# A change to a kernel

A Trainium2 kernel in Tile for eight cores. Each change is traced through the code before it is run; then its result is given, and at the end why.

## The inputs

From the reference program:

~~~python
kernel_name = 'mk_conv_attn_hybrid_d2_conv_nhwc384_r4_f24f1f'
~~~

The reference program's inputs, by name, type and shape, before any split over the cores:

~~~text
x: bfloat16 [32, 16, 16, 96]
L0_conv_w_qkv: bfloat16 [96, 288]
L0_conv_b_qkv: bfloat16 [288]
L0_conv_w_proj: bfloat16 [96, 96]
L0_conv_b_proj: bfloat16 [96]
L1_attn_qkv_w: bfloat16 [96, 288]
L1_attn_qkv_b: bfloat16 [288]
L1_attn_proj_w: bfloat16 [96, 96]
L1_attn_proj_b: bfloat16 [96]
L1_attn_lambda_k1: bfloat16 [12, 8]
L1_attn_lambda_v1: bfloat16 [12, 8]
L1_attn_lambda_k2: bfloat16 [12, 8]
L1_attn_lambda_v2: bfloat16 [12, 8]
L1_ffn_gate_w: bfloat16 [96, 4]
L1_ffn_gate_b: bfloat16 [4]
L1_ffn_w1: bfloat16 [4, 96, 384]
L1_ffn_b1: bfloat16 [4, 384]
L1_ffn_w2: bfloat16 [4, 384, 96]
L1_ffn_b2: bfloat16 [4, 96]
~~~

## The kernel

This version passes the check below.

~~~python
import math
from contextlib import ExitStack
import numpy as np
import ml_dtypes
import concourse.bass as bass
import concourse.tile as tile
from concourse import mybir
from concourse.libnrt import ArmIdentity
from concourse.kernels.custom_comms.operand import get_peer_info
F32 = mybir.dt.float32
BF16 = mybir.dt.bfloat16
I32 = mybir.dt.int32
AF = mybir.ActivationFunctionType
OP = mybir.AluOpType
AX = mybir.AxisListType
PSUM = bass.MemoryType.PSUM
C = 96
NH = 12
HD = 8
NE = 4
HID = 384
SCALE = HD ** -0.5
LAMBDA_INIT = 0.8 - 0.6 * math.exp(-0.3 * (2 - 1))
_PA = {ArmIdentity(k, n=128).logical: ArmIdentity(k, n=128).pa for k in range(128)}
NCH = 2
T = 512
WARM = (0, 0, 0)
LIMIT = 1e30
ONE2 = 1.0019378662109375
def input_shard_spec():
    return {"x": (("core_a", "core_b", "hbm"), None, None, None)}
def _consts():
    f = np.zeros((128, 96 * 3 + 4 + 24), np.float32)
    i = np.arange(96)
    same = (i[:, None] // HD) == (i[None, :] // HD)
    d = (i[:, None] % HD).astype(np.float64) - (i[None, :] % HD)
    f[:96, 0:96] = np.where(same, np.exp(-(d ** 2) / (2 * 0.5 ** 2)), 0.0)
    f[:96, 96:192] = same
    f[:96, 192:288] = np.where((i[:, None] // 3) == (i[None, :] // 3), -1.0 / 768.0, 0.0)
    for hh in range(4):
        f[:96, 288 + hh] = ((i // HD) % 4) == hh
    f[:24, 292:316] = -np.eye(24)
    b = np.zeros((128, 128 * 3 + 2), np.float32)
    b[:, 0:128] = np.eye(128)
    for im in range(2):
        for w in range(2):
            for r in range(8):
                for u in range(2):
                    for hh in range(2):
                        p = ((im * 16 + w * 8 + r) * 2 + u) * 2 + hh
                        q = ((im * 2 + w) * 2 + u) * 16 + r * 2 + hh
                        b[p, 128 + q] = 1.0
    for w in range(2):
        for j in range(4):
            for rh in range(16):
                b[w * 64 + j * 16 + rh, 256 + j * 32 + w * 16 + rh] = 1.0
    b[0:64, 384] = 1.0
    b[64:128, 385] = 1.0
    return f, b.astype(ml_dtypes.bfloat16)
def kernel(tc, ins, outs):
    nc = tc.nc
    out = outs[0]
    fc_np, bc_np = _consts()
    fc_d = nc.inline_tensor(fc_np, name="fconst")
    bc_d = nc.inline_tensor(bc_np, name="bconst")
    with ExitStack() as es:
        cst = es.enter_context(tc.tile_pool(name="cst", bufs=1))
        wk = es.enter_context(tc.tile_pool(name="wk", bufs=1))
        x_tm = [wk.tile([128, 4, C], BF16, name=f"x_tm{c}") for c in range(NCH)]
        xv = ins["x"].rearrange("(c i) h (w j) d -> c (i h w) (j d)", c=NCH, j=4)
        nc.sync.dma_start(out=x_tm[0][:].rearrange("p j c -> p (j c)"), in_=xv[0])
        nc.scalar.dma_start(out=x_tm[1][:].rearrange("p j c -> p (j c)"), in_=xv[1])
        bc = cst.tile([128, 386], BF16, name="bc")
        nc.sync.dma_start(out=bc[:], in_=bc_d[:, :])
        ident, permx, permo, ind = bc[:, 0:128], bc[:, 128:256], bc[:, 256:384], bc[:, 384:386]
        fc = cst.tile([128, 316], F32, name="fc")
        nc.scalar.dma_start(out=fc[:], in_=fc_d[:, :])
        gmask, bones, ggrp = fc[0:96, 0:96], fc[0:96, 96:192], fc[0:96, 192:288]
        hmask, selm = fc[0:96, 288:292], fc[0:24, 292:316]
        nc.scalar.preload_act_table_set("natural_log_exp_and_others")
        wq0 = cst.tile([96, 288], BF16, name="wq0")
        nc.sync.dma_start(out=wq0[:], in_=ins["L0_conv_w_qkv"][:, :])
        ws = [cst.tile([97, 2, 288], BF16, name=f"ws{c}") for c in range(NCH)]
        for c in range(NCH):
            nc.gpsimd.dma_start(out=ws[c][96:97], in_=ins["L0_conv_b_qkv"][None, None, :].broadcast_to([1, 2, 288]))
        wp0 = cst.tile([97, 96], BF16, name="wp0")
        nc.sync.dma_start(out=wp0[0:96, :], in_=ins["L0_conv_w_proj"][:, :])
        nc.sync.dma_start(out=wp0[96:97, :], in_=ins["L0_conv_b_proj"][None, :])
        lqkv = cst.tile([97, 288], BF16, name="lqkv")
        nc.sync.dma_start(out=lqkv[0:96, :], in_=ins["L1_attn_qkv_w"][:, :])
        nc.sync.dma_start(out=lqkv[96:97, :], in_=ins["L1_attn_qkv_b"][None, :])
        lam = cst.tile([96, 4], BF16, name="lam")
        wp1 = cst.tile([96, 96], BF16, name="wp1")
        t1 = [cst.tile([97, 2, 96], BF16, name=f"t1{c}") for c in range(NCH)]
        gw = cst.tile([97, NE], BF16, name="gw")
        w1 = cst.tile([97, NE, HID], BF16, name="w1")
        w2 = cst.tile([128, NE * 3, C], BF16, name="w2")
        b2blk = cst.tile([16, 4, C], BF16, name="b2blk")
        eps = cst.tile([128, 1], F32, name="eps")
        ones = cst.tile([128, 64], BF16, name="ones")
        vflat = [wk.tile([128, 4 * NH * 18], BF16, name=f"vbd{c}") for c in range(NCH)]
        vbd = [t[:].rearrange("p (g h u e) -> p g h u e", g=4, h=NH, u=2) for t in vflat]
        xn = [wk.tile([97, T], BF16, name=f"xn{c}") for c in range(NCH)]
        oT = [wk.tile([97, 4, 128], BF16, name=f"oT{c}") for c in range(NCH)]
        xaT = [wk.tile([97, 4, 128], BF16, name=f"xaT{c}") for c in range(NCH)]
        xfT = [wk.tile([97, 4, 128], BF16, name=f"xfT{c}") for c in range(NCH)]
        qa = [wk.tile([97, 4, 128], BF16, name=f"qa{c}") for c in range(NCH)]
        nc.vector.memset(eps[:], 1e-5)
        ebase = cst.tile([128, 4, NE], F32, name="ebase")
        nc.vector.memset(ebase[:], math.e)
        wtile = cst.tile([128, 256], BF16, name="wtile")
        nc.vector.memset(wtile[:].bitcast(F32), ONE2)
        def one_row(eng, t):
            eng.memset(t.bitcast(F32), ONE2)
        one_row(nc.vector, ones[:])
        for c in range(NCH):
            one_row(nc.vector, xn[c][96:97, :])
        for c in range(NCH):
            nc.vector.memset(vflat[c][:].bitcast(F32), 0.0)
            for u in range(2):
                nc.vector.memset(vbd[c][u * 64:(u + 1) * 64, :, :, u, 8:9], 1.0)
        for t in (oT[0], xaT[0], oT[1], xaT[1], qa[0], qa[1], xfT[0], xfT[1]):
            one_row(nc.gpsimd, t[96:97].rearrange("p j t -> p (j t)"))
        for k, nme in enumerate(("k1", "v1", "k2", "v2")):
            nc.sync.dma_start(out=lam[:, k:k + 1], in_=ins["L1_attn_lambda_" + nme].rearrange("h (d o) -> (h d) o", o=1))
        nc.sync.dma_start(out=wp1[:], in_=ins["L1_attn_proj_w"][:, :])
        for c in range(NCH):
            nc.gpsimd.dma_start(out=t1[c][96:97], in_=ins["L1_attn_proj_b"][None, None, :].broadcast_to([1, 2, 96]))
        nc.sync.dma_start(out=gw[0:96, :], in_=ins["L1_ffn_gate_w"][:, :])
        nc.sync.dma_start(out=gw[96:97, :], in_=ins["L1_ffn_gate_b"][None, :])
        nc.sync.dma_start(out=w1[0:96, :, :], in_=ins["L1_ffn_w1"].rearrange("e d h -> d e h"))
        nc.gpsimd.dma_start(out=w1[96:97, :, :], in_=ins["L1_ffn_b1"][None, :, :])
        nc.gpsimd.dma_start(out=w2[:], in_=ins["L1_ffn_w2"].rearrange("e h d -> (e h) d").rearrange("(n p) d -> p n d", p=128))
        nc.gpsimd.memset(b2blk[:], 0.0)
        for j in range(4):
            nc.gpsimd.dma_start(out=b2blk[j * 4:(j + 1) * 4, j, :], in_=ins["L1_ffn_b2"][:, :])
        gm = cst.tile([96, 96], F32, name="gm")
        rcs = [wk.tile([128, NH, 2], F32, name=f"rcs{k}") for k in range(4)]
        x2s = [wk.tile([128, 4, C], F32, name=f"x2_{c}") for c in range(NCH)]
        qT = [wk.tile([96, T], BF16, name=f"qT{c}") for c in range(NCH)]
        kT = [wk.tile([96, T], BF16, name=f"kT{c}") for c in range(NCH)]
        qx = [wk.tile([96, 4, T], BF16, name=f"qx{c}") for c in range(NCH)]
        sc = [wk.tile([128, 4, NE], F32, name=f"sc{c}") for c in range(NCH)]
        ge = [wk.tile([128, 4, NE], F32, name=f"ge{c}") for c in range(NCH)]
        gates = [wk.tile([128, 4, NE], F32, name=f"gt{c}") for c in range(NCH)]
        def setup(mm):
            lprod = cst.tile([96, 2], F32, name="lprod")
            nc.gpsimd.tensor_tensor(out=lprod[:], in0=lam[:, 0:4:2], in1=lam[:, 1:4:2], op=OP.mult)
            ps = mm()
            nc.tensor.matmul(ps[0:96, 0:2], lhsT=bones, rhs=lprod[:], start=True, stop=True)
            lexp = cst.tile([96, 2], F32, name="lexp")
            nc.scalar.activation(lexp[:], ps[0:96, 0:2], AF.Exp)
            lsc = cst.tile([96, 1], F32, name="lsc")
            nc.gpsimd.tensor_tensor(out=lsc[:], in0=lexp[:, 0:1], in1=lexp[:, 1:2], op=OP.subtract)
            nc.gpsimd.tensor_scalar(out=lsc[:], in0=lsc[:], scalar1=-SCALE, scalar2=SCALE * (1.0 - LAMBDA_INIT), op0=OP.mult, op1=OP.add)
            nc.gpsimd.tensor_scalar(out=gm[:], in0=gmask, scalar1=lsc[:, 0:1], scalar2=None, op0=OP.mult)
        def layernorm(xp, c, nm, xT, mm, sl):
            st = wk.tile([128, 4, 6], F32, name=f"{nm}st{c}{sl}")
            mv = wk.tile([128, 4, 2], F32, name=f"{nm}mv{c}{sl}")
            src = [xp[j // 2][:, (j % 2) * 96:(j % 2 + 1) * 96] for j in range(4)]
            for j in range(4):
                nc.vector.bn_stats(st[:, j, :], src[j])
            for j in range(4):
                nc.vector.bn_aggr(mv[:, j, :], st[:, j, :])
            yield
            rs = wk.tile([128, 4], F32, name=f"{nm}rs{c}{sl}")
            nc.scalar.activation(rs[:], mv[:, :, 1], AF.Ln, bias=eps[:, 0:1])
            nc.scalar.activation(rs[:], rs[:], AF.Exp, scale=-0.5)
            yield
            nb = wk.tile([128, 2], F32, name=f"{nm}nb{c}{sl}")
            nc.vector.scalar_tensor_tensor(out=nb[:], in0=mv[:, 2:4, 0], scalar=-1.0, in1=rs[:, 2:4], op0=OP.mult, op1=OP.mult)
            xh = [wk.tile([128, C], BF16, name=f"{nm}xh{c}{j}{sl}") for j in range(4)]
            pt = [mm(BF16) for _ in range(2)]
            for j in (0, 2, 1, 3):
                if j < 2:
                    nc.vector.tensor_scalar(out=xh[j][:], in0=src[j], scalar1=mv[:, j, 0:1], scalar2=rs[:, j:j + 1],
                                            op0=OP.subtract, op1=OP.mult)
                else:
                    nc.scalar.activation(xh[j][:], src[j], AF.Identity, bias=nb[:, j - 2:j - 1], scale=rs[:, j:j + 1])
            for j in range(4):
                nc.tensor.transpose(pt[j // 2][0:96, (j % 2) * 128:(j % 2 + 1) * 128], xh[j][:], ident)
            yield
            for half in range(2):
                o_ = xT[0:96, half * 2:half * 2 + 2, :].rearrange("p j t -> p (j t)")
                if half == 0:
                    nc.vector.tensor_copy(out=o_, in_=pt[half][0:96, 0:256])
                else:
                    nc.scalar.copy(out=o_, in_=pt[half][0:96, 0:256])
            yield
        def prep(c, mm):
            x = x_tm[c]
            xsq = wk.tile([128, 4, C], BF16, name=f"xsq{c}")
            nc.scalar.activation(xsq[:], x[:], AF.Square)
            pst = mm()
            for j in range(4):
                nc.tensor.matmul(pst[0:96, 0:2], lhsT=x[:, j, :], rhs=ind, start=(j == 0), stop=(j == 3))
            for j in range(4):
                nc.tensor.matmul(pst[0:96, 2:4], lhsT=xsq[:, j, :], rhs=ind, start=(j == 0), stop=(j == 3))
            sst = wk.tile([96, 4], F32, name=f"sst{c}")
            nc.vector.tensor_copy(out=sst[:], in_=pst[0:96, 0:4])
            yield
            pt = mm(BF16)
            for j in range(4):
                nc.tensor.transpose(pt[0:96, j * 128:(j + 1) * 128], x[:, j, :], permx)
            yield
            pg = pst[0:96, 8:12]
            nc.tensor.matmul(pg, lhsT=ggrp, rhs=sst[:], start=True, stop=True)
            gg = wk.tile([96, 4], F32, name=f"gg{c}")
            nc.vector.tensor_copy(out=gg[:], in_=pg)
            msq = wk.tile([96, 2], F32, name=f"msq{c}")
            nc.vector.tensor_tensor(out=msq[:], in0=gg[:, 0:2], in1=gg[:, 0:2], op=OP.mult)
            gv = wk.tile([96, 2], F32, name=f"gv{c}")
            nc.vector.scalar_tensor_tensor(out=gv[:], in0=gg[:, 2:4], scalar=-1.0, in1=msq[:], op0=OP.mult, op1=OP.subtract)
            nc.vector.tensor_scalar(out=gv[:], in0=gv[:], scalar1=0.0, scalar2=1e-5, op0=OP.max, op1=OP.add)
            yield
            grs = wk.tile([96, 2], F32, name=f"grs{c}")
            ptv = pt[0:96, 0:512].rearrange("q (j i v h) -> q i v j h", j=4, i=2, v=4)
            xo = [xn[c][0:96, i * 256:(i + 1) * 256].rearrange("q (v j h) -> q v j h", v=4, j=4) for i in range(2)]
            nc.scalar.activation(xo[0], ptv[:, 0], AF.Identity, bias=gg[:, 0:1])
            nc.scalar.activation(grs[:], gv[:], AF.Ln)
            nc.scalar.activation(grs[:], grs[:], AF.Exp, scale=-0.5)
            nc.scalar.activation(xo[1], ptv[:, 1], AF.Identity, bias=gg[:, 1:2])
            yield
            for i in range(2):
                nc.vector.tensor_scalar(out=ws[c][0:96, i, :], in0=wq0[:], scalar1=grs[:, i:i + 1], scalar2=None, op0=OP.mult)
            yield
            pq, pk, pv = mm(), mm(), mm()
            for i in range(2):
                nc.tensor.matmul(pq[0:96, i * 256:(i + 1) * 256], lhsT=ws[c][:, i, 0:96], rhs=xn[c][:, i * 256:(i + 1) * 256], start=True, stop=True)
            for i in range(2):
                nc.tensor.matmul(pk[0:96, i * 256:(i + 1) * 256], lhsT=ws[c][:, i, 96:192], rhs=xn[c][:, i * 256:(i + 1) * 256], start=True, stop=True)
            for i in range(2):
                for w in range(2):
                    nc.tensor.matmul(pv[:, (i * 2 + w) * 96:(i * 2 + w + 1) * 96], lhsT=xn[c][:, i * 256 + w * 128:i * 256 + (w + 1) * 128],
                                     rhs=ws[c][:, i, 192:288], start=True, stop=True)
            yield
            nc.scalar.activation(qT[c][:], pq[0:96, :], AF.Copy, scale=SCALE)
            nc.scalar.copy(out=kT[c][:], in_=pk[0:96, :])
            yield
            for hh in range(4):
                nc.vector.tensor_scalar(out=qx[c][:, hh, :], in0=qT[c][:], scalar1=hmask[:, hh:hh + 1], scalar2=None, op0=OP.mult)
            yield
            for u in range(2):
                o_ = vbd[c][u * 64:(u + 1) * 64, :, :, u, 0:8]
                i_ = pv[u * 64:(u + 1) * 64, 0:384].rearrange("p (g h d) -> p g h d", g=4, h=NH)
                nc.vector.tensor_copy(out=o_, in_=i_)
            yield
        def win(i, fn):
            for w in range(2):
                for u in range(2):
                    fn(u, w, i * 256 + (w * 2 + u) * 64)
        def rowmax(c, i, mm):
            kx = wk.tile([96, 4, 256], BF16, name=f"kx{c}{i}")
            for hh in range(4):
                nc.vector.tensor_scalar(out=kx[:, hh, :], in0=kT[c][:, i * 256:(i + 1) * 256], scalar1=hmask[:, hh:hh + 1], scalar2=None, op0=OP.mult)
            mrow = wk.tile([24, 24, 128], BF16, name=f"mrow{c}{i}")
            mx = wk.tile([128, 3, 8], BF16, name=f"mx{c}{i}")
            for g in range(3):
                s = mm()
                win(i, lambda u, w, t0: nc.tensor.matmul(
                    s[u * 64:(u + 1) * 64, w * 256:(w + 1) * 256], lhsT=qT[c][g * 32:(g + 1) * 32, t0:t0 + 64],
                    rhs=kx[g * 32:(g + 1) * 32, :, t0 - i * 256:t0 - i * 256 + 64], start=True, stop=True))
                nc.vector.tensor_reduce(mx[:, g, :], s[:].rearrange("p (h s) -> p h s", s=64), axis=AX.X, op=OP.max)
            pm = mm(BF16)
            nc.tensor.transpose(pm[0:24, 0:128], mx[:].rearrange("p g h -> p (g h)"), ident)
            mT = wk.tile([24, 128], BF16, name=f"mT{c}{i}")
            nc.vector.tensor_copy(out=mT[:], in_=pm[0:24, 0:128])
            for k in range(24):
                nc.vector.tensor_scalar(out=mrow[:, k, :], in0=mT[:], scalar1=selm[:, k:k + 1], scalar2=None, op0=OP.mult)
            return mrow
        def scores(c, i, mm, sl=""):
            mrow = rowmax(c, i, mm) if sl else None
            p = wk.tile([128, 3, 2, 4, 64], BF16, name=f"p{c}{i}{sl}")
            for g in range(3):
                s = mm()
                win(i, lambda u, w, t0: nc.tensor.matmul(
                    s[u * 64:(u + 1) * 64, w * 256:(w + 1) * 256], lhsT=kT[c][g * 32:(g + 1) * 32, t0:t0 + 64],
                    rhs=qx[c][g * 32:(g + 1) * 32, :, t0:t0 + 64], start=True, stop=not sl))
                if sl:
                    for u in range(2):
                        nc.tensor.matmul(s[u * 64:(u + 1) * 64, :], lhsT=ones[0:24, 0:64],
                                         rhs=mrow[:, g * 8:(g + 1) * 8, u * 64:(u + 1) * 64], start=False, stop=True)
                nc.scalar.activation(p[:, g].rearrange("p w h t -> p (w h t)"), s[:], AF.Exp)
            return p
        def values(c, i, p, mm, sl=""):
            po = mm()
            for h in range(NH):
                for w in range(2):
                    nc.tensor.matmul(po[w * 64:(w + 1) * 64, h * 18:h * 18 + 18], lhsT=p[:, h // 4, w, h % 4, :],
                                     rhs=vbd[c][:, i * 2 + w, h, :, :], start=True, stop=True)
            pov = po[:, 0:216].rearrange("p (h u e) -> p h u e", u=2, e=9)
            rc = rcs[c * 2 + i]
            nc.vector.reciprocal(rc[:], pov[:, :, :, 8])
            o = [wk.tile([128, C], BF16, name=f"o{c}{i}{u}{sl}") for u in range(2)]
            for u in range(2):
                nc.vector.tensor_tensor(out=o[u][:].rearrange("p (h d) -> p h d", d=8), in0=pov[:, :, u, 0:8],
                                        in1=rc[:, :, u:u + 1].broadcast_to([128, NH, 8]), op=OP.mult)
            yield
            pt = mm(BF16)
            for u in range(2):
                nc.tensor.transpose(pt[0:96, u * 128:(u + 1) * 128], o[u][:], permo)
            o_ = oT[c][0:96, :, i * 64:(i + 1) * 64].rearrange("q j (r u h) -> q j r u h", u=2, h=2)
            i_ = pt[0:96, 0:256].rearrange("q (u j r h) -> q j r u h", u=2, j=4, h=2)
            nc.vector.tensor_copy(out=o_, in_=i_)
            yield
        def tail(c, mm, sl=""):
            x = x_tm[c]
            def proj(ps, stop):
                for half in range(2):
                    nc.tensor.matmul(ps[half][:, 0:192], lhsT=ident, rhs=x[:, half * 2:half * 2 + 2, :].rearrange("p j c -> p (j c)"), start=True, stop=False)
                    for jj in range(2):
                        nc.tensor.matmul(ps[half][:, jj * 96:(jj + 1) * 96], lhsT=oT[c][:, half * 2 + jj, :], rhs=wp0[:], start=False, stop=stop and jj == 1)
            px1 = [mm(), mm()]
            proj(px1, True)
            xT = xaT[c]
            yield from layernorm(px1, c, "a", xT, mm, sl)
            fk = wk.tile([128, 4, 192], BF16, name=f"fk{c}{sl}")
            pkv = [mm() for _ in range(2)]
            ex = [wk.tile([128, 384], BF16, name=f"ex{c}{half}{sl}") for half in range(2)]
            for half in range(2):
                for jj in range(2):
                    nc.tensor.matmul(pkv[half][:, jj * 192:(jj + 1) * 192], lhsT=xT[:, half * 2 + jj, :], rhs=lqkv[:, 96:288], start=True, stop=True)
                nc.scalar.activation(ex[half][:], pkv[half][:, 0:384], AF.Exp)
            pq = mm()
            nc.tensor.matmul(pq[0:96, :], lhsT=lqkv[:, 0:96], rhs=xT[:].rearrange("p j t -> p (j t)"), start=True, stop=True)
            yield
            for half in range(2):
                nc.vector.tensor_scalar(out=ex[half][:], in0=ex[half][:], scalar1=1.0, scalar2=None, op0=OP.min)
                nc.vector.scalar_tensor_tensor(out=fk[:, half * 2:half * 2 + 2, :].rearrange("p j n -> p (j n)"), in0=pkv[half][:, 0:384],
                                               scalar=0.0, in1=ex[half][:], op0=OP.max, op1=OP.add)
            nc.scalar.copy(out=qa[c][0:96].rearrange("p j t -> p (j t)"), in_=pq[0:96, :])
            px2 = [mm(), mm()]
            proj(px2, False)
            yield
            ag = wk.tile([96, 2, 96], BF16, name=f"ag{c}{sl}")
            pa = [mm() for _ in range(2)]
            for i in range(2):
                for j in range(4):
                    nc.tensor.matmul(pa[i][0:96, 0:96], lhsT=fk[i * 64:(i + 1) * 64, j, 96:192], rhs=fk[i * 64:(i + 1) * 64, j, 0:96],
                                     start=(j == 0), stop=(j == 3))
                nc.vector.tensor_tensor(out=ag[:, i, :], in0=pa[i][0:96, 0:96], in1=gm[:], op=OP.mult)
            yield
            pt1 = mm()
            for i in range(2):
                nc.tensor.matmul(pt1[0:96, i * 96:(i + 1) * 96], lhsT=ag[:, i, :], rhs=wp1[:], start=True, stop=True)
            nc.scalar.copy(out=t1[c][0:96].rearrange("p i n -> p (i n)"), in_=pt1[0:96, 0:192])
            yield
            for j in range(4):
                for i in range(2):
                    nc.tensor.matmul(px2[j // 2][i * 64:(i + 1) * 64, (j % 2) * 96:(j % 2 + 1) * 96], lhsT=qa[c][:, j, i * 64:(i + 1) * 64],
                                     rhs=t1[c][:, i, :], start=False, stop=(j % 2 == 1))
            yield from layernorm(px2, c, "f", xfT[c], mm, sl)
            for half in range(2):
                x2h = x2s[c][:, half * 2:half * 2 + 2, :].rearrange("p j c -> p (j c)")
                if c == 0:
                    nc.scalar.copy(out=x2h, in_=px2[half][:, 0:192])
                else:
                    nc.vector.tensor_copy(out=x2h, in_=px2[half][:, 0:192])
            if c == NCH - 1:
                nc.scalar.preload_act_table_set("gelu_and_others")
            pgt = mm()
            for j in range(4):
                nc.tensor.matmul(pgt[:, j * 4:(j + 1) * 4], lhsT=xfT[c][:, j, :], rhs=gw[:], start=True, stop=True)
            s_, g_ = sc[c], ge[c]
            pg_ = pgt[:, 0:16].rearrange("p (j e) -> p j e", e=NE)
            mx = wk.tile([128, 4, 1], F32, name=f"mxg{c}{sl}")
            nc.vector.tensor_reduce(mx[:], pg_, axis=AX.X, op=OP.max)
            nc.vector.tensor_tensor(out=s_[:], in0=pg_, in1=mx[:].broadcast_to([128, 4, NE]), op=OP.subtract)
            if c == 0:
                nc.scalar.activation(g_[:], s_[:], AF.Exp)
            else:
                nc.gpsimd.tensor_tensor(out=g_[:], in0=ebase[:], in1=s_[:], op=OP.pow)
            yield
        def gate(c, ytile):
            s_, g_ = sc[c], ge[c]
            rank = wk.tile([128, 4, 4], F32, name=f"rank{c}")
            cmp = wk.tile([128, 4, 4, 4], F32, name=f"cmp{c}")
            nc.gpsimd.memset(cmp[:], 0.0)
            for e in range(NE):
                if e > 0:
                    nc.vector.tensor_tensor(out=cmp[:, :, e, 0:e], in0=s_[:, :, 0:e], in1=s_[:, :, e:e + 1].broadcast_to([128, 4, e]), op=OP.is_ge)
                if e < NE - 1:
                    nc.vector.tensor_tensor(out=cmp[:, :, e, e + 1:4], in0=s_[:, :, e + 1:4], in1=s_[:, :, e:e + 1].broadcast_to([128, 4, 3 - e]), op=OP.is_gt)
            nc.vector.tensor_reduce(rank[:], cmp[:], axis=AX.X, op=OP.add)
            gk = wk.tile([128, 4, 4], F32, name=f"gk{c}")
            nc.vector.scalar_tensor_tensor(out=gk[:], in0=rank[:], scalar=2.0, in1=g_[:], op0=OP.is_lt, op1=OP.mult)
            zs = wk.tile([128, 4, 2], F32, name=f"zs{c}")
            nc.vector.tensor_reduce(zs[:, :, 0:1], g_[:], axis=AX.X, op=OP.add)
            nc.vector.tensor_reduce(zs[:, :, 1:2], gk[:], axis=AX.X, op=OP.add)
            den = wk.tile([128, 4, 1], F32, name=f"den{c}")
            nc.vector.scalar_tensor_tensor(out=den[:, :, 0], in0=zs[:, :, 0], scalar=1e-9, in1=zs[:, :, 1], op0=OP.mult, op1=OP.add)
            nc.vector.reciprocal(den[:], den[:])
            nc.vector.tensor_tensor(out=gates[c][:], in0=gk[:], in1=den[:].broadcast_to([128, 4, 4]), op=OP.mult)
            gb = wk.tile([128, 16], BF16, name=f"gb{c}")
            nc.gpsimd.tensor_copy(out=gb[:], in_=gates[c][:].rearrange("p j e -> p (j e)"))
            pgT = ytile(BF16)
            nc.tensor.transpose(pgT[0:16, 0:128], gb[:], ident)
            gT = wk.tile([16, 128], BF16, name=f"gT{c}")
            nc.vector.tensor_copy(out=gT[:], in_=pgT[0:16, 0:128])
            pgb = ytile(F32)
            nc.tensor.matmul(pgb[:, 0:384], lhsT=gT[:], rhs=b2blk[:].rearrange("p j c -> p (j c)"), start=True, stop=True)
            x2 = x2s[c][:].rearrange("p j c -> p (j c)")
            nc.vector.tensor_tensor(out=x2, in0=pgb[:, 0:384], in1=x2, op=OP.add)
        def pools(st, sl=""):
            sm = st.enter_context(tc.tile_pool(name=f"m{sl}", bufs=7, space=PSUM, reuse_waits="tile"))
            def mm(dt=F32):
                return sm.tile([128, 512 if dt == F32 else 1024], dt, name=f"mm{sl}")
            return mm
        ORDERED = {mybir.EngineType.PE, mybir.EngineType.Activation, mybir.EngineType.DVE}
        def step(*gens):
            for g in gens:
                next(g, None)
        def drain(g):
            for _ in g:
                pass
        with ExitStack() as st:
            mm = pools(st)
            wp = st.enter_context(tc.tile_pool(name="wp", bufs=1, space=PSUM))
            wps = wp.tile([128, 256], F32, name="wps")
            st.enter_context(tc.manual_schedule(engines=ORDERED))
            def warm(n):
                for _ in range(n):
                    nc.tensor.matmul(wps[:], lhsT=wtile[:, 0:128], rhs=wtile[:], start=True, stop=True)
            warm(WARM[0])
            A, B = prep(0, mm), prep(1, mm)
            step(A, A, A)
            warm(WARM[1])
            step(B, B)
            step(A)
            step(B)
            step(A, A, B)
            warm(WARM[1])
            step(A, A)
            P, V = {}, {}
            P[0] = scores(0, 0, mm)
            step(B, B)
            step(A)
            step(B)
            P[1] = scores(0, 1, mm)
            step(B)
            V[0] = values(0, 0, P[0], mm)
            step(V[0])
            P[2] = scores(1, 0, mm)
            step(B)
            step(V[0])
            V[1] = values(0, 1, P[1], mm)
            step(V[1])
            P[3] = scores(1, 1, mm)
            step(V[1])
            TA, TB = tail(0, mm), tail(1, mm)
            step(TA)
            setup(mm)
            V[2] = values(1, 0, P[2], mm)
            step(V[2], TA, V[2], TA)
            V[3] = values(1, 1, P[3], mm)
            step(V[3], TA, V[3])
            step(TB)
            good = wk.tile([128, 2, 96], BF16, name="good")
            for k in range(4):
                rf = rcs[k][:].rearrange("p h u -> p (h u)")
                nc.gpsimd.tensor_scalar(out=good[:, 0, k * 24:(k + 1) * 24], in0=rf, scalar1=LIMIT, scalar2=None, op0=OP.is_le)
                nc.gpsimd.tensor_scalar(out=good[:, 1, k * 24:(k + 1) * 24], in0=rf, scalar1=1.0 / LIMIT, scalar2=None, op0=OP.is_ge)
            for k in range(20):
                step(TA)
                warm(WARM[2] if k < 12 else 0)
                step(TB)
                warm(WARM[2] if k < 12 else 0)
                if k == 5:
                    pb = mm()
                    nc.tensor.matmul(pb[0:1, 0:192], lhsT=ones[:, 0:1], rhs=good[:].rearrange("p n k -> p (n k)"), start=True, stop=True)
                    flag = wk.tile([1, 1], I32, name="flag")
                    with nc.allow_low_precision("a flag"):
                        nc.vector.tensor_reduce(flag[:], pb[0:1, 0:192], axis=AX.X, op=OP.min)
        rv = nc.values_load(flag[0:1, 0:1], min_val=0, max_val=128, skip_runtime_bounds_check_because="a count of partitions")
        for c in range(NCH):
            with tc.If(rv < 128), ExitStack() as st:
                mm = pools(st, f"s{c}")
                for i in range(2):
                    drain(values(c, i, scores(c, i, mm, "s"), mm, "s"))
        with tc.If(rv < 128), ExitStack() as st:
            mm = pools(st, "st")
            for c in range(NCH):
                drain(tail(c, mm, "s"))
        recv = wk.tile([128, NCH, 8, 384], BF16, name="recv")
        mine = [wk.tile([128, 4, C], BF16, name=f"mine{c}") for c in range(NCH)]
        with ExitStack() as st:
            big = st.enter_context(tc.tile_pool(name="big", bufs=2, space=PSUM, reuse_waits="tile"))
            yp = st.enter_context(tc.tile_pool(name="yp", bufs=2, space=PSUM, reuse_waits="tile"))
            def ytile(dt):
                return yp.tile([128, 512 if dt == F32 else 1024], dt, name="py")
            st.enter_context(tc.manual_schedule(engines=ORDERED))
            hs, acc = {}, list(x2s)
            def hidden(c, e):
                hp = big.tile([128, 3, 512], F32, name="big")
                for k in range(3):
                    nc.tensor.matmul(hp[:, k, :], lhsT=w1[:, e, k * 128:(k + 1) * 128], rhs=xfT[c][:].rearrange("p j t -> p (j t)"),
                                     start=True, stop=True)
                h = hs[c, e] = wk.tile([128, 3, 512], BF16, tag="h", bufs=3, name="h")
                nc.scalar.activation(h[:], hp[:], AF.Gelu)
            def combine(c, e):
                h, py = hs[c, e], ytile(F32)
                dst = mine[c] if e == NE - 1 else wk.tile([128, 4, C], F32, tag="acc", bufs=2, name="acc")
                for j in range(4):
                    for k in range(3):
                        nc.tensor.matmul(py[:, j * 96:(j + 1) * 96], lhsT=h[:, k, j * 128:(j + 1) * 128], rhs=w2[:, e * 3 + k, :],
                                         start=(k == 0), stop=(k == 2))
                for j in range(4):
                    nc.vector.scalar_tensor_tensor(out=dst[:, j, :], in0=py[:, j * 96:(j + 1) * 96], scalar=gates[c][:, j, e:e + 1],
                                                   in1=acc[c][:, j, :], op0=OP.mult, op1=OP.add)
                acc[c] = dst
            order = [(c, e) for c in range(NCH) for e in range(NE)]
            hidden(*order[0])
            hidden(*order[1])
            gate(0, ytile)
            for k, ce in enumerate(order):
                combine(*ce)
                if k + 2 < len(order):
                    hidden(*order[k + 2])
                if k == 0:
                    gate(1, ytile)
        ov = out.rearrange("(r c i) h (w j) d -> c (i h w) r (j d)", r=8, c=NCH, j=4)
        with tc.collective(replica_groups=[list(range(8))], shared_outs=[recv[:]], sems=NCH) as cc:
            for arm in tc.SwitchCoreId([mybir.EngineType.Pool, mybir.EngineType.SP], n=128):
                rank = arm.logical % 8
                root = arm.logical - rank
                if rank == 0:
                    cc.wait_entry_barrier(synchronizes=[recv[:]])
                    for c in range(NCH):
                        cc.wait_inc(cc.sems[c], sum(_inc(root + r, root) for r in range(1, 8)), acquire=[recv[:, c]])
                        nc.sync.dma_start(out=ov[c, :, 0, :], in_=mine[c][:].rearrange("p j c -> p (j c)"))
                        nc.sync.dma_start(out=ov[c, :, 1:8, :], in_=recv[:, c, 1:8, :])
                else:
                    peer = get_peer_info(_PA[arm.logical], _PA[root])
                    for c in range(NCH):
                        cc.remote_dma(recv[:, c, rank, :], mine[c][:].rearrange("p j c -> p (j c)"), remote_sem=cc.sems[c],
                                      pid=peer.peer_pid, routing_id=peer.peer_routing_id, dma_engine_mask=peer.peer_dma_mask)
def _inc(src, dst):
    return bin(get_peer_info(_PA[src], _PA[dst]).peer_dma_mask).count("1")
~~~

## The check

Each version is built for the chip and then run in the instruction-level simulator with its race detector on. The run must end, and the outputs must be finite and agree with the reference within bounds. A version can fail by a data race, a semaphore race, a deadlock, NaN or inf, wrong values, a read of memory that it has not written, or a refusal by the build. The simulator fills memory that was never written with NaN and refuses most reads of bytes that still belong to an earlier tile. Tile gives a tile its slot at its first write; tiles of one tag take their slots in the order in which the code first writes them, while other ready work may be reordered; a deadlock over slots is found when the kernel is built. The race detector takes semaphore waits and drains, with what follows from them, as order. Queue order serves between TensorE's matmuls and transposes, except in the row-tile case below; on another engine it does not order a compute instruction's write after an earlier compute instruction's read, whatever the distance. It also counts as data races, when nothing orders them, two engines on one PSUM bank and 32-partition quadrant, reads included; two matmuls from different row tiles of one tiling mode into one bank and quadrant; and two Pool instructions in which different Q7 cores both read or both write the same 16 partitions, the cores being counted from each operand's start partition. A wait on an engine's compute instruction covers its earlier compute instructions. Most reads of SBUF or PSUM bytes last written under another tensor's name are refused, padding included.

## Change 1, to the kernel above

~~~diff
--- before.py
+++ after.py
@@ -460,27 +460,30 @@
                 rf = rcs[k][:].rearrange("p h u -> p (h u)")
                 nc.gpsimd.tensor_scalar(out=good[:, 0, k * 24:(k + 1) * 24], in0=rf, scalar1=LIMIT, scalar2=None, op0=OP.is_le)
                 nc.gpsimd.tensor_scalar(out=good[:, 1, k * 24:(k + 1) * 24], in0=rf, scalar1=1.0 / LIMIT, scalar2=None, op0=OP.is_ge)
-            for k in range(20):
+            def attn_again(c):
+                with tc.If(rv < 128):
+                    for i in range(2):
+                        drain(values(c, i, scores(c, i, mm, "s"), mm, "s"))
+                    nc.scalar.preload_act_table_set("natural_log_exp_and_others")
+            rv = None
+            for k in range(14):
                 step(TA)
-                warm(WARM[2] if k < 12 else 0)
                 step(TB)
-                warm(WARM[2] if k < 12 else 0)
-                if k == 5:
+                if k == 2:
                     pb = mm()
                     nc.tensor.matmul(pb[0:1, 0:192], lhsT=ones[:, 0:1], rhs=good[:].rearrange("p n k -> p (n k)"), start=True, stop=True)
                     flag = wk.tile([1, 1], I32, name="flag")
                     with nc.allow_low_precision("a flag"):
                         nc.vector.tensor_reduce(flag[:], pb[0:1, 0:192], axis=AX.X, op=OP.min)
-        rv = nc.values_load(flag[0:1, 0:1], min_val=0, max_val=128, skip_runtime_bounds_check_because="a count of partitions")
-        for c in range(NCH):
-            with tc.If(rv < 128), ExitStack() as st:
-                mm = pools(st, f"s{c}")
-                for i in range(2):
-                    drain(values(c, i, scores(c, i, mm, "s"), mm, "s"))
-        with tc.If(rv < 128), ExitStack() as st:
-            mm = pools(st, "st")
-            for c in range(NCH):
-                drain(tail(c, mm, "s"))
+                if k == 4:
+                    rv = nc.values_load(flag[0:1, 0:1], min_val=0, max_val=128, skip_runtime_bounds_check_because="a count of partitions")
+                if k in (6, 8):
+                    attn_again((k - 6) // 2)
+            drain(TA)
+            drain(TB)
+            with tc.If(rv < 128):
+                for c in range(NCH):
+                    drain(tail(c, mm, "s"))
         recv = wk.tile([128, NCH, 8, 384], BF16, name="recv")
         mine = [wk.tile([128, 4, C], BF16, name=f"mine{c}") for c in range(NCH)]
         with ExitStack() as st:
~~~

### Trace

1. Hunk by hunk.
   - A nested function `attn_again(c)` is added. It reruns `scores` and `values` with `sl="s"` inside `tc.If(rv < 128)`, takes PSUM tiles from the main pool (tag `mm`, 7 banks) and ends with a table preload.
   - `rv = None` is set before the loop.
   - The loop goes from 20 to 14 trips and the `warm` calls go.
   - The `pb`/`flag` block moves from k==5 to k==2.
   - `values_load` moves into the loop at k==4, and the two reruns sit at k==6 and k==8.
   - The separate pools `ms0`, `ms1` and `mst` disappear. The tail rerun becomes one `If` inside the main PSUM scope.

2. Warm calls. `WARM = (0, 0, 0)`, so `warm(WARM[2] ...)` issued nothing. No instruction or wait is lost with them.

3. Where do the generators stand? `tail` yields 13 times:
   - 1 to 4: layernorm "a" (stats, rs, transposes, copies);
   - 5: `pkv`, `pq`; 6: `fk`, `px2`; 7: `ag`; 8: `t1`;
   - 9 to 12: layernorm "f"; 13: x2s and gate scores.

   Before the loop TA has taken steps 1, 2, 3, 4 and TB step 1. Trip k therefore runs TA 5+k and TB 2+k. At k=0 these are 5 and 2, at k=6 they are 11 and 8, and at k=8 they are 13 and 10. TB reaches 13 at k=11 and is exhausted at k=12. Fourteen trips finish both, so the two `drain` calls add nothing.

4. Is the flag ready at k=2? `good` is written on Pool before the loop, after `step(V[3], TA, V[3])` has written `rcs[3]`. `pb` reads `good`, and `flag` is reduced by DVE in the same trip. `values_load` comes two trips later and reads `flag` under its own name. `rv` is assigned at k=4, before `attn_again` reads it through the closure at k=6. It is not None then.

5. PSUM slots at k=2. After TA7 the `px2` pair of TA is live and `pa` has been consumed by the multiply into `ag`. After TB4 its `px1` and `pt` tiles have had their last reads. Two slots are held, so `pb` fits.

6. PSUM slots at k=3 and k=4. TB5 holds `pkv` (2) and `pq` (1) beside TA's `px2` (2), which makes 5. TB6 opens its own `px2` (2) for 7 of 7 at most. The relative offset of TA and TB is unchanged, so this peak is the one the unchanged step order already has.

7. PSUM slots at the first rerun, k=6. Can it deadlock?
   - TA11 has written `pt` (2), read only in TA12. TA's `px2` (2) stays until the x2s copies of TA13. That makes 4.
   - TB8 keeps `px2` (2), while `pt1` was read by `nc.scalar.copy(out=t1...)` in that same step. The total is 6 live and one slot free.
   - In `rowmax` each `s` gets its matmuls and then `tensor_reduce`, its last read, before the next `s`. `pm` is copied to `mT`. In `scores` each `s` ends with the Exp. In `values`, `po` ends with the two multiplies before `pt` is written, and `pt` ends with the copy to `oT`.

   At most one tile is live at a time, so one slot suffices. It is slow, but no cycle forms: none of these reads needs TA12 or TB9.

8. Slots at k=8. TA13 has copied `px2` and consumed `pgt`. TB10 holds `px2` (2). Five are free for `attn_again(1)`.

9. Slots in the last `If`. Everything of TA and TB is finished. One `tail(c, mm, "s")` peaks at `pkv` 2, `pq` 1, `px2` 2, which is 5 of 7. The calls are drained one after the other.

10. Does an `If` in the middle of TB's accumulation group spoil it? `proj(px2, False)` opened the group in TB6, and TB9 adds with `start=False`. By the Trainium skill, a `first_mm` clears bits only over its own 2 KiB bank and written quadrants. The rerun's `start=True` matmuls land in another slot, hence another bank, so TB's partial sums and bits survive.

11. Row tiles. The rerun's score matmuls use K=32 at `g * 32`, and successive `s` tiles may now share one bank. Two different row tiles in one bank and quadrant would be a conflict. Between g and g+1 stands the reduce (or Exp) of tile g, which waits for its matmuls, and the next tile waits for that reader before it takes the slot. This is ordered by semaphores rather than by the queue. Within one tile, the `ones[0:24]` matmuls start at row 0 and add to bytes written by row group g, exactly as the rerun's text had it. That text is unaltered and runs only if the branch is taken.

12. If the branch is skipped, does a slot lose its wait? `pt1`'s reader on ScalarE may be awaited only inside the skipped block, after which a later tile takes that bank. Tile tracks dependencies across an `If` as a unit. The earlier version depended on the same thing when the `m` banks went to the conditional pools and then to `big`. How the join is built is not printed here; Tile's semaphores are the cover.

13. Data overwritten by the reruns. `oT[0]` is rewritten at k=6; TA's readers of it are steps 1 and 6 (k=1). `oT[1]` is rewritten at k=8; TB6 read it at k=4. `rcs` was read by `good` before the loop. When the branch is taken, the final `tail` reads the corrected `oT` and rewrites `qa`, `t1`, `xfT`, `x2s`, `sc` and `ge`. `gate` and `hidden` come later, so the values agree on both paths.

14. Activation tables. The rerun uses Exp and then reloads the natural-log set, so both paths leave `k in (6, 8)` with a set that serves Ln and Exp. The gelu preload comes in TB13 at k=11, after both. The last `If` starts from gelu, and the Trainium skill says the back end puts a load before every activation that needs one.

15. SBUF. The tiles with suffix "s" keep their names and shapes and are each made once, so space does not grow. PSUM is 7 banks plus `wps`, 8 in all.

16. Is an `If` or `values_load` legal inside `manual_schedule(engines=ORDERED)`? No printed line forbids it, and the builder's rule is not shown. This is the remaining uncertainty.

17. Weighing. No certain fault appears. The riskiest new access is the rerun's `s` tile at k=6 with 6 of 7 banks held. It is closed by the single-tile liveness of `rowmax`, `scores` and `values`, each ending in a read before the next `mm()` write. Next is the build's view of control flow inside the ordered schedule, with a slot deadlock or refusal as the likeliest failure. The forecast is a pass.

Verdict before the run: it passes the check (chance of passing: 69 in 100).

### Result

The version deadlocked.

~~~text
concourse.bass_interp.DeadlockException: Deadlock detected!
Tile mm_765 (needed by I-757, BassTileConditionalBlock from kernel.py::464) is waiting for a slot of tag 'mm' (without tag= or offset=, a tile's tag is its name) of pool 'm' (bufs=7); only 6 of that tag's slots are held (by mm_623, mm_624, mm_706, mm_707, mm_743, mm_744), but this control-flow block can't start until as many are free as its body uses.
If the tiles on a line above must be live at the same time, raise bufs= for their tag or give some of them another tag.
Core 0, ins I-983, InstTensorCopy from kernel.py::186 deadlocked waiting for instruction I-757, BassTileConditionalBlock from kernel.py::464 to start in instruction I-983
Core 0, ins I-984, InstTensorCopy from kernel.py::188 deadlocked waiting for instruction I-757, BassTileConditionalBlock from kernel.py::464 to start in instruction I-984
Core 0, ins I-985, InstMatmult from kernel.py::350 deadlocked waiting for instruction I-757, BassTileConditionalBlock from kernel.py::464 to start in instruction I-985
Core 0, ins I-986, InstMatmult from kernel.py::350 deadlocked waiting for instruction I-985, InstMatmult from kernel.py::350 to start in instruction I-986
Core 0, ins I-987, InstMatmult from kernel.py::350 deadlocked waiting for instruction I-986, InstMatmult from kernel.py::350 to start in instruction I-987
Core 0, ins I-989, InstMatmult from kernel.py::350 deadlocked waiting for instruction I-988, InstMatmult from 
~~~

## Trying a fix

The message says that block I-757 cannot start until tag 'mm' has as many free slots as its body uses; six of seven are held. At k=6 the code gives six: TA's px2 pair, its pt pair from step 11, TB's px2 pair. TA's pt copies come in step 12, after the block in the ordered queues, and I-983 and I-984 (lines 186 and 188), likely those copies, wait for I-757. So one free slot is not enough, although each rerun tile dies early. The line `if k in (6, 8):` set it off; at k=8 TB's px2 pair is still held too. How many slots a body needs is not printed. A repair must start both reruns with none held: k=12 and 13, since TB13 runs at k=11. The last block already stands there.

~~~diff
--- before.py
+++ after.py
@@ -478,6 +478,6 @@
                 if k == 4:
                     rv = nc.values_load(flag[0:1, 0:1], min_val=0, max_val=128, skip_runtime_bounds_check_because="a count of partitions")
-                if k in (6, 8):
-                    attn_again((k - 6) // 2)
+                if k in (12, 13):
+                    attn_again(k - 12)
             drain(TA)
             drain(TB)
~~~

After k=11 every read of a tail tile stands ahead of the reruns, so all seven slots can come free for each block, whatever its body counts. The order is again tails, reruns, tail rerun, and the loop, early flag and shared pool stay. The reruns now follow the gelu preload; the last block ends with its own gelu preload, so a taken path returns to that set. The remaining risk is a build rule on blocks in the ordered schedule that the deadlock hid. Chance of passing: 82 in 100.

The patched version passed the check.

The pass shows that the build accepts both reruns in the main pool at k=12 and 13, and control flow inside the ordered schedule. Whether the run took the branch is not printed, and it was not run on a chip. The patch cures the fault, giving up their place between tail steps. "A repair must start both reruns with none held" is too strong: the message also offers another tag, and held slots do no harm if the reads that free them stand ahead of the block. The rerun's Exp, ahead of its natural-log preload, already undoes TB13's gelu set on the taken path; the preload could be dropped, which is untested.

## Why change 1 failed

The deciding rule comes from the message: a control-flow block waits at its start for the slots that its whole body uses, however briefly each tile inside it lives. One block makes 18 `mm()` calls, nine for each `i`: four in `rowmax`, three in `scores`, two in `values`. How many slots that counts as is not printed; it is more than one, since one free slot was refused, and at most seven, since the patched version builds with `bufs=7`. In the first kernel the reruns took their tiles from pools of their own, opened after the main pool had closed, so no tail tile could hold their slots.

On a chip. The build stops while the instructions are being ordered, so no program exists and nothing reaches a chip.

The trace in hindsight. Step 7 went wrong. It counted six held slots and one free correctly, then wrote "so one slot suffices" and "no cycle forms: none of these reads needs TA12 or TB9". That assumed, unchecked, that the block may start on one slot and recycle it inside. Step 12 itself called an `If` a unit, but step 7 did not apply that to its slots.

The printed code shows the danger: the reads that free `pt` are `nc.vector.tensor_copy(out=o_, in_=pt[half][0:96, 0:256])` and its ScalarE partner, one trip later on ordered engines.

Step 8's count of five free slots at k=8 follows from the code, but whether five are enough for the body was never tested, since the patched version has no rerun there. Step 9's last `If` did pass in the main pool, with all tail tiles finished, which does not show that its peak of five is the right measure.

Step 16's doubt is settled by the pass: `values_load` and the blocks are accepted inside the ordered schedule. Step 17 named a slot deadlock or a refusal as the likeliest failure, yet treated the slot risk as closed.

To carry over. When a conditional block moves into a manually ordered stretch and shares a pool tag with it, compare the slots free at its start with what its whole body uses, not with its largest live set. Then check whether the reads that would free the held slots are issued behind the block.
